# A change to a kernel

A Trainium2 kernel in raw Bass. Each change is traced through the code before it is run; then its result is given, and at the end why.

## The inputs

From the reference program:

~~~python
kernel_name = 'mk_xattn_ffn_d2_seqx_r4_e23bf9'
~~~

The reference program's inputs, by name, type and shape:

~~~text
x: float32 [32, 112, 256]
ctx_1024: float32 [32, 375, 256]
L0_xattn_Wq: float32 [256, 256]
L0_xattn_bq: float32 [256]
L0_xattn_Wk: float32 [256, 256]
L0_xattn_bk: float32 [256]
L0_xattn_Wv: float32 [256, 256]
L0_xattn_bv: float32 [256]
L0_ffn_qweights: int32 [6, 256, 256]
L0_ffn_scales: float32 [6, 256, 16]
L0_ffn_biases: float32 [6, 256]
L0_ffn_lora_a: float32 [6, 32, 256]
L0_ffn_lora_b: float32 [6, 256, 32]
L0_ffn_ln_gamma: float32 [3, 256]
L0_ffn_ln_beta: float32 [3, 256]
L1_xattn_w_q: float32 [256, 256]
L1_xattn_w_kv: float32 [512, 256]
L1_xattn_w_out: float32 [256, 256]
L1_xattn_b_out: float32 [256]
L1_ffn_norm1_w: float32 [256]
L1_ffn_w1: float32 [1024, 256]
L1_ffn_act_scale: float32 [1]
L1_ffn_act_bias: float32 [1]
L1_ffn_norm2_w: float32 [1024]
L1_ffn_w2: float32 [256, 1024]
~~~

## The kernel

This version passes the check below. Parts that the changes do not touch are left out, as marked.

~~~python
from contextlib import ExitStack
import concourse.bass as bass
from concourse import mybir
F32 = mybir.dt.float32
BF16 = mybir.dt.bfloat16
I32 = mybir.dt.int32
ALU = mybir.AluOpType
ACT = mybir.ActivationFunctionType
AX_X = mybir.AxisListType.X
P = 128
ROUND = 12582912.0
def xattn_ffn_kernel(
    nc, x, ctx_1024, L0_xattn_Wq, L0_xattn_bq, L0_xattn_Wk, L0_xattn_bk, L0_xattn_Wv, L0_xattn_bv,
    L0_ffn_qweights, L0_ffn_scales, L0_ffn_biases, L0_ffn_lora_a, L0_ffn_lora_b, L0_ffn_ln_gamma,
    L0_ffn_ln_beta, L1_xattn_w_q, L1_xattn_w_kv, L1_xattn_w_out, L1_xattn_b_out, L1_ffn_norm1_w,
    L1_ffn_w1, L1_ffn_act_scale, L1_ffn_act_bias, L1_ffn_norm2_w, L1_ffn_w2, out,
):
    B, L, D = x.shape
    T = ctx_1024.shape[1]
    KC = D // P
    TC = 3
    TP = T // TC
    H, DH = 16, D // 16
    H8 = P // DH
    AHEAD = 7
    HQ = H // 4
    VW = DH + 1
    NLIN = L0_ffn_qweights.shape[0]
    NBLK = NLIN // 2
    GROUPS = L0_ffn_scales.shape[2]
    R = L0_ffn_lora_a.shape[1]
    GB = 4
    NG = B // GB
    GN = GB * L
    HID = L1_ffn_w1.shape[0]
    HC = HID // P
    SLOTS = 6
    KS = SLOTS * DH
    LN_EPS, RMS_EPS, Q_EPS = 1e-5, 1e-8, 1e-5
    assert TP * TC == T and KS + 3 <= P and NG % 2 == 0 and B % 2 == 0
    kd = nc.dram_tensor("k_parts_dram", [B, 3, DH, H, T], BF16, kind="Internal").ap()
    qd = nc.dram_tensor("q_parts_dram", [3, B, KC, DH, H8, L], BF16, kind="Internal").ap()
    with ExitStack() as ctx:
        def alloc(stack, name, shape, dt=F32):
            return stack.enter_context(nc.sbuf_tensor(name, shape, dt))
        def sb(name, shape, dt=F32):
            return alloc(ctx, name, shape, dt)
        def sem(name):
            return ctx.enter_context(nc.semaphore(name))
# ... lines 50 to 65 left out
        def eb(name, shape, dt=F32):
            return alloc(early, name, shape, dt)
# ... lines 68 to 86 left out
        def b1(name, shape, dt=F32):
            return alloc(s1, name, shape, dt)
# ... lines 89 to 110 left out
        def b2(name, shape, dt=F32):
            return alloc(s2, name, shape, dt)
# ... lines 113 to 124 left out
        def b3(name, shape, dt=F32):
            return alloc(s3, name, shape, dt)
# ... lines 127 to 129 left out
        VPAD = 16
# ... lines 131 to 143 left out
        def b4(name, shape, dt=F32):
            return alloc(s4, name, shape, dt)
# ... lines 146 to 169 left out
        def stage(n, *dims):
            a = v_all[:, at[0]:at[0] + n]
            at[0] += n
            names = "abcd"[:len(dims)]
            if len(dims) < 2:
                return a
            spec = f"p ({' '.join(names)}) -> p {' '.join(names)}"
            return a.rearrange(spec, **{c: v for c, v in zip(names[:-1], dims[:-1])})
# ... lines 178 to 201 left out
        bank = ctx.enter_context(nc.psum_tensor("bank", [P, 8, 512], F32))
        def banks(i, n):
            return bank[:, i:i + n, :].rearrange("p a b -> p (a b)")
# ... lines 205 to 212 left out
        LIN = [banks(4 * s, 2)[0:L, :].rearrange("p (t d) -> p t d", t=GB) for s in range(2)]
        YT = [bank[:, 4 * s + 2:4 * s + 4, 0:GN] for s in range(2)]
# ... lines 215 to 225 left out
        def sems(names):
            return [sem(n) for n in names.split()]
# ... lines 228 to 235 left out
        ENG = ("pe", "act", "dve", "pool", "sp")
        stage_done = {e: sem(f"stage_done_{e}") for e in ENG}
        def stage_end(eng, me, n):
            eng.drain().then_inc(stage_done[me], 1)
            for e in ENG:
                if e != me:
                    eng.wait_ge(stage_done[e], n)
# ... lines 243 to 255 left out
        (c_ones, c_A, c_mx, c_nparts, c_np, c_mT, c_mrow, m_in, c_B, c_P, c_PV, c_pvs, c_FA,
         c_rden, c_on, c_FB, c_oT, c_FC, c_x4, c_stats, c_vaug, c_x3b, c_zeros) = sems(
            "c_ones c_A c_mx c_nparts c_np c_mT c_mrow m_in c_B c_P c_PV c_pvs c_FA "
            "c_rden c_on c_FB c_oT c_FC c_x4 c_stats c_vaug c_x3b c_zeros")
        (g_pre, g_y, g_am, g_cstep, g_sh, g_xq, g_T1, g_xqT, g_M1, g_th, g_uh, g_gh, g_am2, g_ss,
         g_r0, g_r, g_mstep, g_k2, g_d2, g_gq, g_T2, g_hqT, g_M2, g_out, pstep4, g_xr, g_y0, g_hh) = sems(
            "g_pre g_y g_am g_cstep g_sh g_xq g_T1 g_xqT g_M1 g_th g_uh g_gh g_am2 g_ss "
            "g_r0 g_r g_mstep g_k2 g_d2 g_gq g_T2 g_hqT g_M2 g_out pstep4 g_xr g_y0 g_hh")
        out_stored = [sem(f"out_stored{i}") for i in range(2)]
        def row(b):
            return bass.ds(b, 1)
        def apart(eng, passed):
            eng.sem_inc(passed, 1)
        def over_batches(eng, step, tail=0):
            step(0, 0, 0)
            step(1, 1, 0)
            with eng.Fori(0, (B - 2 - tail) // 2) as i:
                step(2 * i + 2, 0, i + 1)
                step(2 * i + 3, 1, i + 1)
            for b in range(B - tail, B):
                step(b, b % 2, b // 2)
        def over_thirds(eng, step):
# ... lines 278 to 287 left out
        def _(sp):
            def attn_w(dst, w):
                sp.dma_start(dst, w.rearrange("(k p) d -> p k d", p=P)).then_inc(ld_attn, 16)
# ... lines 291 to 318 left out
            def everywhere(dst, vec, n):
                sp.dma_start(dst, vec.rearrange("(a n) -> a n", a=1).broadcast_to([P, n])).then_inc(ld_bc, 16)
# ... lines 321 to 329 left out
            def load_ctx(b, par, n):
                if not isinstance(b, int) or b >= 2:
                    sp.wait_ge(a_AT, b - 1)
                sp.dma_start(cnat[par][:, :, :],
                             ctx_1024[row(b)].rearrange("o (c p) d -> p (o c) d", p=TP)).then_inc(ctx_in[par], 16)
            def store_k(b, par, n):
                sp.wait_ge(a_k3, b + 1)
                for s in range(3):
                    for c in range(KC):
                        sp.dma_start(kd[row(b), s, :, c * H8:(c + 1) * H8].rearrange("o d h t -> (o d) h t"),
                                     kp[par][:, s, c]).then_inc(k_stored[par], 16)
# ... lines 341 to 365 left out
            def load_k(b, par):
                at_row = 0
                for part, reps in ((0, 3), (1, 2), (2, 1)):
                    n = reps * DH
                    one = kd[row(b), part].rearrange("o d h t -> (o d) (h t)")
                    sp.dma_start(ks[par][at_row:at_row + n, 0:H * T], one.unsqueeze(0).broadcast_to([reps, DH, H * T])
                                 ).then_inc(k_in[par], 16)
                    at_row += n
            def load_q(b, par):
                at_row = 0
                for parts in (3, 2, 1):
                    n = parts * DH
                    for c in range(KC):
                        sp.dma_start(qs[par][at_row:at_row + n, c * H8 * L:(c + 1) * H8 * L],
                                     qd[0:parts, row(b), c].rearrange("s o d h l -> (s o) d (h l)")).then_inc(q_in[par], 16)
                    at_row += n
            def rows_m(b, par):
                sp.wait_ge(c_mrow, b + 1)
                sp.dma_start(qs[par][KS:KS + 3, 0:H * L].rearrange("p (h l) -> p h l", h=H),
                             mrow[0:3 * H, :]).then_inc(m_in, 16)
# ... lines 386 to 402 left out
            def store_out(b, par, n):
                sp.wait_ge(g_out, b + 1)
                sp.dma_start(out[row(b)].rearrange("o l d -> (o l) d"), ot4[par][:, :]).then_inc(out_stored[par], 16)
            over_batches(sp, store_out)
            for par in range(2):
                sp.wait_ge(out_stored[par], 16 * (B // 2))
        @block.gpsimd
        def _(pool):
# ... lines 411 to 444 left out
            def split_k(b, par, n):
                pool.wait_ge(a_kr, b + 1)
                apart(pool, passed_pool)
                pool.tensor_copy(kp[par][:, 1], kr[:, :, :]).then_inc(a_k2, 1)
                pool.wait_ge(a_k2, b + 1)
                pool.tensor_tensor(kp[par][:, 2], kr[:, :, :], kp[par][:, 1], ALU.subtract).then_inc(a_k3, 1)
# ... lines 451 to 460 left out
            def root(i, k, s):
                e = 5 * i + k + 1
                pool.wait_ge(f_mv[s], e)
                apart(pool, passed_pool)
                pool.tensor_scalar(ve2[s][:, :], mv2[s][:, :, 1], LN_EPS, None, ALU.add).then_inc(f_ve[s], 1)
                pool.wait_ge(f_ve[s], e)
                pool.tensor_tensor(rs2[s][:, :], ve2[s][:, :], mhalf[0:L, 0:GB], ALU.pow).then_inc(f_rs[s], 1)
            def roots(i, more):
                root(i, 0, 1)
                root(i, 1, 1)
                for k in range(2, NBLK + 2):
                    root(i, k, 0)
                    root(i, k, 1)
                if more:
                    root(i + 1, 0, 0)
                    root(i + 1, 1, 0)
# ... lines 477 to 480 left out
            roots(NG // 2 - 1, False)
            stage_end(pool, "pool", 3)
            def lay_v(b, par, n):
                if not isinstance(b, int) or b >= 3:
                    pool.wait_ge(c_PV, 12 * (b - 2))
                pool.tensor_copy(vaug[par][:, :, 0:H * VW].rearrange("p c (h w) -> p c h w", w=VW)[:, :, :, 0:DH],
                                 v_view[0:TP, row(b), :].rearrange("p o (c h w) -> p (o c) h w", c=TC, w=DH)
                                 ).then_inc(c_vaug, 1)
                x_row = xs[:, row(b), :].rearrange("p o d -> p (o d)")
                pool.tensor_tensor(x_row, x_row, bout_bc[0:L, :], ALU.add).then_inc(c_x3b, 1)
            for b in range(3):
                lay_v(b, b, 0)
            with pool.Fori(0, (B - 3) // 3) as i:
                for m in range(3):
                    lay_v(3 * i + 3 + m, m, i)
            for b in range(B - B % 3, B):
                lay_v(b, b % 3, 0)
            stage_end(pool, "pool", 4)
            steps = [0]
            def link(ins):
                steps[0] += 1
                ins.then_inc(pstep4, 1)
                pool.wait_ge(pstep4, steps[0])
            link(pool.tensor_scalar(t4[:, :], mv4[:, :, 1], LN_EPS, None, ALU.add))
            link(pool.tensor_tensor(rs4[:, :], t4[:, :], mhalf[0:L, :], ALU.pow))
            link(pool.tensor_tensor(t4[:, :], mv4[:, :, 1], rs4[:, :], ALU.mult))
            link(pool.tensor_tensor(t4[:, :], t4[:, :], rs4[:, :], ALU.mult))
            link(pool.tensor_scalar(t4[:, :], t4[:, :], RMS_EPS, None, ALU.add))
            link(pool.tensor_tensor(rr4[:, :], t4[:, :], mhalf[0:L, :], ALU.pow))
            link(pool.tensor_tensor(sc4[:, :], rs4[:, :], rr4[:, :], ALU.mult))
            link(pool.tensor_tensor(t4[:, :], mv4[:, :, 0], sc4[:, :], ALU.mult))
            link(pool.tensor_scalar(nms4[:, :], t4[:, :], -1.0, None, ALU.mult))
            pool.tensor_scalar(fw[:, :], wmean[:, :], 1.0 / 127.0, None, ALU.mult).then_inc(g_pre, 1)
            def rms_x(b, par):
                if not isinstance(b, int) or b >= 1:
                    pool.wait_ge(g_y, b)
                if not isinstance(b, int) or b >= 2:
                    pool.wait_ge(g_sh, b - 1)
                pool.tensor_tensor(xr4[:, :], xs[:, row(b), :].rearrange("p o d -> p (o d)"),
                                   sc4[:, row(b)].broadcast_to([L, D]), ALU.mult).then_inc(g_xr, 1)
                pool.wait_ge(g_xr, b + 1)
                pool.tensor_tensor(y4[par][:, :], xr4[:, :], nms4[:, row(b)].broadcast_to([L, D]),
                                   ALU.add).then_inc(g_y0, 1)
                pool.wait_ge(g_y0, b + 1)
                pool.tensor_tensor(y4[par][:, :], y4[par][:, :], n1_bc[0:L, :], ALU.mult).then_inc(g_y, 1)
            def hidden(b, par):
                pool.wait_ge(g_ss, b + 1)
                apart(pool, passed_pool)
                pool.tensor_scalar(am4[par][:, 4:5], am4[par][:, 3:4], 1.0 / HID, RMS_EPS, ALU.mult, ALU.add).then_inc(g_r0, 1)
                pool.wait_ge(g_r0, b + 1)
                pool.tensor_tensor(am4[par][:, 5:6], am4[par][:, 4:5], mhalf[0:L, 0:1], ALU.pow).then_inc(g_r, 1)
            def step4(b, par, n):
                if not isinstance(b, int) or b < B - 2:
                    rms_x(b + 2, par)
                hidden(b, par)
            pool.wait_ge(ld_norm, 32)
            rms_x(0, 0)
            rms_x(1, 1)
            over_batches(pool, step4, tail=2)
        @block.scalar
        def _(act):
            job = [0]
            def leave(dst, src, bias=None):
                act.wait_ge(w_job, job[0] + 1)
                if bias is None:
                    act.activation(dst, src, ACT.Copy).then_inc(w_evac, 1)
                else:
                    act.activation(dst, src, ACT.Copy, bias=bias).then_inc(w_evac, 1)
                job[0] += 1
            def jb():
                return bank[:, job[0] % 8, :]
            leave(Aqk[:, :, :], jb().rearrange("p (k d) -> p k d", k=KC))
            leave(wr_bc[:, :], jb()[:, 0:D])
            leave(cq[:, :], jb()[:, 0:KC])
            leave(bqbk[:, :], jb()[:, 0:1])
            for dst in (wvT0, wk1T, wv1T, wq1T, woT):
                leave(dst[:, :, :], jb().rearrange("p (k d) -> p k d", k=KC))
            for i in range(NLIN // 2):
                leave(lbT[0:R, 2 * i:2 * i + 2], jb()[0:R, :].rearrange("p (k d) -> p k d", k=2))
            for i in range(NLIN):
                leave(wffT[:, i], jb().rearrange("p (k d) -> p k d", k=KC))
            act.wait_ge(ld_w12, 32)
            act.activation(wjunk, rw1.rearrange("p k d -> p (k d)"), ACT.Abs, accum_out=wabs[:, 0:1]).then_inc(wabs_ready, 1)
            act.wait_ge(wabs_ready, 1)
            act.activation(wjunk, rw2.rearrange("p k d -> p (k d)"), ACT.Abs, accum_out=wabs[:, 1:2]).then_inc(wabs_ready, 1)
            for k in range(KC):
                for half in range(2):
                    leave(w1T[:, k, half * 512:(half + 1) * 512], jb(), bias=-ROUND)
            for c in range(0, HC, 2):
                leave(w2T[:, c:c + 2, :], jb().rearrange("p (k d) -> p k d", k=2), bias=-ROUND)
            stage_end(act, "act", 1)
            def att_out(b, par):
                act.wait_ge(a_AT, b + 1)
                act.activation(atT[:, :, :], AT1, ACT.Copy).then_inc(a_ATs, 1)
            def step1(b, par, n):
                act.wait_ge(a_T, b + 1)
                act.activation(ctxT[:, 1, :], KT1[:, 1, :], ACT.Copy).then_inc(a_ctxT1, 1)
                if not isinstance(b, int) or b >= 1:
                    att_out(b - 1, 1 - par)
                act.wait_ge(a_bias, b + 1)
                act.activation(pr[:, :], S1, ACT.Exp, bias=ebias[:, :], accum_out=psum_row[:, :]).then_inc(a_P, 1)
                act.wait_ge(a_K, b + 1)
                if not isinstance(b, int) or b >= 2:
                    act.wait_ge(k_stored[par], 96 * n)
                act.activation(kp[par][:, 0], KT1, ACT.Copy).then_inc(a_k1, 1)
                act.wait_ge(a_V, b + 1)
                act.activation(v_view[0:TP, row(b), :].rearrange("p o n -> p (o n)"), V1, ACT.Copy).then_inc(a_Vs, 1)
            over_batches(act, step1)
            att_out(B - 1, 1)
            stage_end(act, "act", 2)
            def plain(i, k, s, dst):
                act.wait_ge(f_T[s], 5 * i + k + 1)
                act.activation(dst[s][:, :, :], YT[s], ACT.Copy).then_inc(f_yT[s], 1)
            def gelu(i, k, s):
                act.wait_ge(f_T[s], 5 * i + k + 2)
                for c in range(KC):
                    last = act.activation(yT[s][:, c, :], YT[s][:, c, :], ACT.Gelu,
                                          bias=bcol[:, k, c:c + 1], scale=gcol[:, k, c:c + 1])
                last.then_inc(f_yT[s], 1)
            def q_first(i, s):
                act.wait_ge(q_free, i + 1)
                act.wait_ge(f_q[s], i + 1)
                act.activation(qp[s][:, 0], YT[s], ACT.Copy, scale=DH ** -0.5).then_inc(f_qa[s], 1)
            def q_second(i, s):
                act.wait_ge(f_qb[s], 2 * i + 1)
                act.activation(qp[s][:, 1], qr[:, :, :], ACT.Copy).then_inc(f_qa[s], 1)
            def turn2(i, more):
                plain(i, 0, 1, hT)
                for k in range(NBLK):
                    gelu(i, k, 0)
                    gelu(i, k, 1)
                plain(i, NBLK + 1, 0, yT)
                q_first(i, 0)
                q_second(i, 0)
                plain(i, NBLK + 1, 1, yT)
                if more:
                    plain(i + 1, 0, 0, hT)
                q_first(i, 1)
                q_second(i, 1)
            plain(0, 0, 0, hT)
            with act.Fori(0, NG // 2 - 1) as i:
                turn2(i, True)
            turn2(NG // 2 - 1, False)
            stage_end(act, "act", 3)
            def exps(b, u):
                act.wait_ge(c_B, 12 * b + u + 1)
                if not isinstance(b, int) or 12 * b + u >= 4:
                    act.wait_ge(c_PV, 12 * b + u - 3)
                act.activation(pT[:, u % 4, :], B3[u % 3][0:TP], ACT.Exp).then_inc(c_P, 1)
            def pv_out(b):
                act.wait_ge(c_PV, 12 * b + 12)
                act.activation(pvs[:, :, :], PV3, ACT.Copy).then_inc(c_pvs, 1)
            def o_out(b):
                act.wait_ge(c_FB, b + 1)
                act.activation(oT[:, :, :], OT3, ACT.Copy).then_inc(c_oT, 1)
            def m_out(b):
                act.wait_ge(c_mT, b + 1)
                act.activation(mrow[:, :], M3, ACT.Copy).then_inc(c_mrow, 1)
            def step3(b, par, n):
                if not isinstance(b, int) or b >= 1:
                    pv_out(b - 1)
                for u in range(12):
                    exps(b, u)
                    if u == 3 and (not isinstance(b, int) or b >= 1):
                        o_out(b - 1)
                    if u == 10 and (not isinstance(b, int) or b < B - 1):
                        m_out(b + 1)
            m_out(0)
            over_thirds(act, step3)
            pv_out(B - 1)
            o_out(B - 1)
            stage_end(act, "act", 4)
            def relu(b, par):
                act.wait_ge(g_M1, b + 1)
                act.activation(th[par][:, :], H4[par], ACT.Relu, scale=am4[par][:, 2:3]).then_inc(g_th, 1)
                act.wait_ge(g_th, b + 1)
                act.activation(uh[par][:, :], th[par][:, :], ACT.Square).then_inc(g_uh, 1)
            def squares(b, par):
                act.wait_ge(g_hh, b + 1)
                act.activation(sq4[:, :], th[par][:, :], ACT.Square, accum_out=am4[par][:, 3:4]).then_inc(g_ss, 1)
            def shift_up(b, par):
                act.wait_ge(g_k2, b + 1)
                act.activation(uh[par][:, :], gh[par][:, :], ACT.Identity, scale=am4[par][:, 6:7],
                               bias=roundc[0:L, :]).then_inc(g_d2, 1)
            def xq_out(b, par):
                act.wait_ge(g_T1, b + 1)
                act.activation(xqT[:, :, :], XT4, ACT.Copy, bias=-ROUND).then_inc(g_xqT, 1)
            def hq_out(b, par):
                act.wait_ge(g_T2, b + 1)
                act.activation(hqT[:, :, :].rearrange("p (a c) l -> p a (c l)", a=2), HT4, ACT.Copy, bias=-ROUND).then_inc(g_hqT, 1)
            def step4(b, par, n):
                later = not isinstance(b, int) or b >= 1
                relu(b, par)
                if later:
                    shift_up(b - 1, 1 - par)
                squares(b, par)
                if later:
                    hq_out(b - 1, 1 - par)
                if not isinstance(b, int) or b < B - 1:
                    xq_out(b + 1, 1 - par)
            xq_out(0, 0)
            over_batches(act, step4, tail=2)
            shift_up(B - 1, 1)
            hq_out(B - 1, 1)
        @block.vector
        def _(dve):
            chain = [0]
            def link(ins):
                chain[0] += 1
                ins.then_inc(dstep, 1)
                dve.wait_ge(dstep, chain[0])
            dve.wait_ge(ld_attn, 80)
            for k in range(KC):
                last = dve.tensor_copy(bk_bc[:, k, :], bkc[:, k:k + 1].broadcast_to([P, P]))
            last.then_inc(bk_ready, 1)
            dve.wait_ge(ld_x, 64)
            for b in range(B):
                dve.bn_stats(bst[:, b, :], xs[:, b, :]).then_inc(dstep, 1)
            chain[0] += B
            for b in range(B):
                dve.wait_ge(dstep, b + 1)
                dve.bn_aggr(mvx[:, b, :], bst[:, b, :]).then_inc(mvx_ready, 1)
            dve.wait_ge(ld_ffq, 16 * NLIN)
            dve.wait_ge(ld_ffs, 16 * (2 * NLIN + 2 + 3 * NBLK))
            for i in range(NLIN):
                link(dve.tensor_scalar(deq[:, i], rqi[:, i], 1.0 / 7.5, -1.0, ALU.mult, ALU.add))
                for k in range(KC):
                    last = dve.tensor_tensor(
                        deq[:, i, k].rearrange("p (g n) -> p g n", g=GROUPS),
                        deq[:, i, k].rearrange("p (g n) -> p g n", g=GROUPS),
                        rsc[:, i, k].unsqueeze(2).broadcast_to([P, GROUPS, D // GROUPS]), ALU.mult)
                last.then_inc(deq_ready, 1)
            link(dve.tensor_copy(b1p[0:1, 0], rb1[0:1]))
            link(dve.tensor_tensor(rb1r[0:1], rb1[0:1], b1p[0:1, 0], ALU.subtract))
            link(dve.tensor_copy(b1p[0:1, 1], rb1r[0:1]))
            link(dve.tensor_tensor(b1p[0:1, 2], rb1r[0:1], b1p[0:1, 1], ALU.subtract))
            dve.memset(b1parts[:, :, :], 0.0).then_inc(b1p_ready, 3)
            dve.wait_ge(wabs_sum, 1)
            link(dve.tensor_scalar(wmean[:, :], bank[:, 2, 0:2], 1.0 / (HID * D), Q_EPS, ALU.mult, ALU.max))
            link(dve.reciprocal(wscale, wmean[:, :]))
            for j, w in enumerate((rw1, rw2)):
                w = w.rearrange("p k d -> p (k d)")
                link(dve.tensor_scalar(w, w, wscale[:, j:j + 1], ROUND, ALU.mult, ALU.add))
                dve.tensor_scalar(w, w, ROUND + 1.0, ROUND - 1.0, ALU.min, ALU.max).then_inc(wtern_ready, 1)
            stage_end(dve, "dve", 1)
            def x2(b, par):
                dve.wait_ge(a_O, b + 1)
                dve.wait_ge(a_xbv, b + 1)
                dve.wait_ge(a_rinv, b + 1)
                dve.scalar_tensor_tensor(xs[:, row(b), :].rearrange("p o d -> p (o d)"), O1, rinv[:, :],
                                         xbv[par][:, :], ALU.mult, ALU.add).then_inc(a_x2, 1)
            def step1(b, par, n):
                dve.wait_ge(a_T, b + 1)
                dve.tensor_copy(xnT[:, :, :], XT1).then_inc(a_xnT, 1)
                dve.tensor_copy(ctxT[:, 0, :], KT1[:, 0, :]).then_inc(a_ctxT0, 1)
                dve.wait_ge(a_xn, b + 1)
# ... lines 737 to 760 left out
                dve.tensor_copy(prT[:, :, :], PT1).then_inc(a_PTs, 1)
            over_batches(dve, step1)
            x2(B - 1, 1)
            stage_end(dve, "dve", 2)
# ... lines 765 to 774 left out
            def norm(e, s, tile):
                dve.wait_ge(f_mv[s], e + 1)
                dve.wait_ge(f_rs[s], e + 1)
                for t in range(GB):
                    last = dve.tensor_scalar(yn[s][:, t, :], tile(t), mv2[s][:, t, 0:1], rs2[s][:, t:t + 1],
                                             ALU.subtract, ALU.mult)
                last.then_inc(f_yn[s], 1)
            def norm_rows(i, k, s):
                def tile(t):
                    return xs[:, row((2 * i + s) * GB + t), :].rearrange("p o d -> p (o d)")
                stats(5 * i + k, s, tile)
                norm(5 * i + k, s, tile)
            def norm_lin(i, k, s):
                def tile(t):
                    return LIN[s][:, t, :]
                def ready(t):
                    dve.wait_ge(f_lin1[s], 4 * (3 * i + k) + t // 2 * 2 + 2)
                stats(5 * i + k + 1, s, tile, ready)
                norm(5 * i + k + 1, s, tile)
            def residual(i, k, s):
                dve.wait_ge(f_lin2[s], 3 * i + k + 1)
                for c in range(KC):
                    last = dve.scalar_tensor_tensor(hT[s][:, c, :], YT[s][:, c, :], b2col[:, k, c:c + 1],
                                                    hT[s][:, c, :], ALU.add, ALU.add)
                last.then_inc(f_h[s], 1)
            def x3(i, s):
                group = xs[:, bass.ds((2 * i + s) * GB, GB), :]
                dve.wait_ge(f_hT[s], i + 1)
                dve.tensor_tensor(group, LIN[s], group, ALU.add).then_inc(f_x3[s], 1)
                dve.wait_ge(f_x3[s], i + 1)
                apart(dve, passed_dve)
                norm_rows(i, NBLK + 1, s)
            def q_left(i, s):
                dve.wait_ge(f_qb[1 - s], 2 * i + 2 * s)
                dve.wait_ge(f_qa[s], 2 * i + 1)
                for c in range(KC):
                    last = dve.scalar_tensor_tensor(qr[:, c, :], YT[s][:, c, :], DH ** -0.5, qp[s][:, 0, c],
                                                    ALU.mult, ALU.subtract)
                last.then_inc(f_qb[s], 1)
            def q_third(i, s):
                dve.wait_ge(f_qa[s], 2 * i + 2)
                dve.tensor_tensor(qp[s][:, 2], qr[:, :, :], qp[s][:, 1], ALU.subtract).then_inc(f_qb[s], 1)
            def turn2(i, more):
                norm_rows(i, 0, 1)
                norm_lin(i, 0, 1)
                for k in range(NBLK):
                    residual(i, k, 0)
                    if k < NBLK - 1:
                        norm_lin(i, k + 1, 0)
                    else:
                        x3(i, 0)
                    residual(i, k, 1)
# ... lines 827 to 830 left out
                q_third(i, 0)
                if more:
                    norm_rows(i + 1, 0, 0)
                q_left(i, 1)
                q_third(i, 1)
                if more:
                    norm_lin(i + 1, 0, 0)
            norm_rows(0, 0, 0)
# ... lines 839 to 858 left out
            def maxima(b, h):
                dve.wait_ge(c_A, 16 * b + h + 1)
                dve.tensor_reduce(nm[:, h:h + 1], A3[h % 3][0:L], AX_X, ALU.max, negate=True).then_inc(c_mx, 1)
# ... lines 862 to 870 left out
            def norm_o(b):
                f3 = F3.rearrange("p g (j n) -> p (g j) n", j=4)
                dve.wait_ge(c_FA, b + 1)
                dve.reciprocal(rden[:, :], f3[:, :, DH]).then_inc(c_rden, 1)
                dve.wait_ge(c_rden, b + 1)
                dve.tensor_tensor(on[:, :].rearrange("p (h d) -> p h d", h=H), f3[:, :, 0:DH],
                                  rden[:, :].unsqueeze(2).broadcast_to([L, H, DH]), ALU.mult).then_inc(c_on, 1)
            def x4(b):
                dve.wait_ge(c_FC, b + 1)
                dve.wait_ge(c_x3b, b + 1)
                x_row = xs[:, row(b), :].rearrange("p o d -> p (o d)")
                dve.tensor_tensor(x_row, O3, x_row, ALU.add).then_inc(c_x4, 1)
            def stats4(b):
                dve.wait_ge(c_x4, b + 1)
                apart(dve, passed_dve)
                dve.bn_stats(bs3[:, :], xs[:, row(b), :].rearrange("p o d -> p (o d)")).then_inc(c_stats, 1)
            def aggregate4(b):
                dve.wait_ge(c_stats, 2 * b + 1)
                apart(dve, passed_dve)
                dve.bn_aggr(mv3[:, :], bs3[:, :]).then_inc(c_stats, 1)
            def keep4(b):
                dve.wait_ge(c_stats, 2 * b + 2)
                dve.tensor_copy(mv4[:, row(b), :].rearrange("p o d -> p (o d)"), mv3[:, :])
            def step3(b, par, n):
                later = not isinstance(b, int) or b >= 1
                last = (par + 2) % 3
                for k in range(H):
                    if k < H - AHEAD:
                        if not isinstance(b, int) or b < B - 1:
                            maxima(b + 1, k + AHEAD)
                    elif not isinstance(b, int) or b < B - 2:
                        maxima(b + 2, k - (H - AHEAD))
                    if later and k == 1:
                        norm_o(b - 1)
                    if later and k == 5:
                        x4(b - 1)
                    if later and k == 10:
                        stats4(b - 1)
                    if later and k == 11:
                        aggregate4(b - 1)
                    if later and k == 12:
                        keep4(b - 1)
                    if k == H - AHEAD - 1 and (not isinstance(b, int) or b < B - 1):
                        parts_m(b + 1)
            for h in range(H):
                maxima(0, h)
            parts_m(0)
            for h in range(AHEAD):
                maxima(1, h)
            over_thirds(dve, step3)
            norm_o(B - 1)
            x4(B - 1)
            stats4(B - 1)
            aggregate4(B - 1)
            keep4(B - 1)
            stage_end(dve, "dve", 4)
            dve.wait_ge(g_pre, 1)
            dve.wait_ge(ld_norm, 32)
            dve.memset(roundc[:, :], ROUND)
            def clip(dst, src, sig):
                dve.tensor_scalar(dst, src, ROUND + 127.0, ROUND - 128.0, ALU.min, ALU.max).then_inc(sig, 1)
            def activate(b, par):
                dve.wait_ge(g_uh, b + 1)
                dve.tensor_scalar(th[par][:, :], uh[par][:, :], asc[0:L, :], abi[0:L, :],
                                  ALU.mult, ALU.add).then_inc(g_hh, 1)
            def max_x(b, par):
                dve.wait_ge(g_y, b + 1)
                dve.tensor_reduce(am4[par][:, 0:1], y4[par][:, :], AX_X, ALU.max, apply_absolute_value=True).then_inc(g_am, 1)
            def factor_x(b, par):
                dve.wait_ge(g_am, b + 1)
                dve.tensor_scalar(am4[par][:, 8:9], am4[par][:, 0:1], Q_EPS, 1.0 / 127.0, ALU.max, ALU.mult).then_inc(g_cstep, 1)
            def factors_x(b, par):
                dve.wait_ge(g_cstep, 2 * b + 1)
                dve.reciprocal(am4[par][:, 1:2], am4[par][:, 8:9]).then_inc(g_cstep, 1)
                dve.tensor_scalar(am4[par][:, 2:3], am4[par][:, 0:1], Q_EPS, fw[0:L, 0:1], ALU.max, ALU.mult)
            def round_x(b, par):
                dve.wait_ge(g_cstep, 2 * b + 2)
                dve.tensor_scalar(yw4[:, :], y4[par][:, :], am4[par][:, 1:2], ROUND, ALU.mult, ALU.add).then_inc(g_sh, 1)
            def clip_x(b, par):
                dve.wait_ge(g_sh, b + 1)
                clip(xq4[:, :], yw4[:, :], g_xq)
            def weigh_h(b, par):
                dve.wait_ge(g_hh, b + 1)
                dve.tensor_tensor(gh[par][:, :], th[par][:, :], n2_bc[0:L, :], ALU.mult).then_inc(g_gh, 1)
            def max_h(b, par):
                dve.wait_ge(g_gh, b + 1)
                dve.tensor_reduce(am4[par][:, 9:10], gh[par][:, :], AX_X, ALU.max, apply_absolute_value=True).then_inc(g_am2, 1)
            def factors_h(b, par):
                a = am4[par]
                dve.wait_ge(g_am2, b + 1)
                dve.wait_ge(g_r, b + 1)
                dve.tensor_scalar(a[:, 10:11], a[:, 9:10], a[:, 5:6], Q_EPS, ALU.mult, ALU.max).then_inc(g_mstep, 1)
                dve.wait_ge(g_mstep, 3 * b + 1)
                dve.tensor_scalar(a[:, 11:12], a[:, 10:11], 1.0 / 127.0, None, ALU.mult).then_inc(g_mstep, 1)
                dve.tensor_scalar(a[:, 7:8], a[:, 10:11], fw[0:L, 1:2], None, ALU.mult)
                dve.wait_ge(g_mstep, 3 * b + 2)
                dve.reciprocal(a[:, 12:13], a[:, 11:12]).then_inc(g_mstep, 1)
                dve.wait_ge(g_mstep, 3 * b + 3)
                dve.tensor_scalar(a[:, 6:7], a[:, 12:13], a[:, 5:6], None, ALU.mult).then_inc(g_k2, 1)
            def clip_h(b, par):
                dve.wait_ge(g_d2, b + 1)
                clip(hq4[:, :], uh[par][:, :], g_gq)
            def result(b, par):
                dve.wait_ge(g_M2, b + 1)
                dve.scalar_tensor_tensor(ot4[par][:, :], Y4, am4[par][:, 7:8], xs[:, row(b), :].rearrange("p o d -> p (o d)"),
                                         ALU.mult, ALU.add).then_inc(g_out, 1)
            def step4(b, par, n):
                m = 1 - par
                later = not isinstance(b, int) or b >= 1
                more = not isinstance(b, int) or b < B - 1
                if more:
                    max_x(b + 1, m)
                activate(b, par)
                if more:
                    factor_x(b + 1, m)
                weigh_h(b, par)
                if more:
                    factors_x(b + 1, m)
                if later:
                    clip_h(b - 1, m)
                if more:
                    round_x(b + 1, m)
                max_h(b, par)
                if more:
                    clip_x(b + 1, m)
                if later:
                    if not isinstance(b, int) or b >= 3:
                        dve.wait_ge(out_stored[m], 16 * (n if par else n - 1))
                    result(b - 1, m)
                factors_h(b, par)
            max_x(0, 0)
            factor_x(0, 0)
            factors_x(0, 0)
            round_x(0, 0)
            clip_x(0, 0)
            step4(0, 0, 0)
            step4(1, 1, 0)
            step4(2, 0, 1)
            step4(3, 1, 1)
            with dve.Fori(0, (B - 6) // 2) as i:
                step4(2 * i + 4, 0, i + 2)
                step4(2 * i + 5, 1, i + 2)
            step4(B - 2, 0, B // 2 - 1)
            step4(B - 1, 1, B // 2 - 1)
            clip_h(B - 1, 1)
            dve.wait_ge(out_stored[1], 16 * (B // 2 - 1))
            result(B - 1, 1)
        @block.tensor
        def _(pe):
            mm = pe.matmul
            job = [0]
            def jb():
                if job[0] >= 8:
                    pe.wait_ge(w_evac, job[0] - 7)
                return bank[:, job[0] % 8, :]
            def done(ins):
                ins.then_inc(w_job, 1)
                job[0] += 1
            def over_rows(o, lhs, rhs):
                for k in range(KC):
                    last = mm(o, lhs(k), rhs(k), start=(k == 0), stop=(k == KC - 1))
                return last
            pe.wait_ge(id_made, 1)
            pe.wait_ge(ld_attn, 80)
            o = jb()
            for m in range(KC):
                last = over_rows(o[:, m * D:(m + 1) * D], lambda k: rWq[:, k, m * P:(m + 1) * P], lambda k: rWk[:, k, :])
            done(last)
            o = jb()
            pe.wait_ge(bk_ready, 1)
            done(over_rows(o[:, 0:D], lambda k: bk_bc[:, k, :], lambda k: rWq[:, k, :]))
            o = jb()
            for m in range(KC):
                last = over_rows(o[:, m:m + 1], lambda k: rWk[:, k, m * P:(m + 1) * P], lambda k: bqc[:, k:k + 1])
            done(last)
            o = jb()
            done(over_rows(o[:, 0:1], lambda k: bk_bc[:, k, :], lambda k: bqc[:, k:k + 1]))
            def transposed(w):
                o = jb()
                for k in range(KC):
                    for m in range(KC):
                        last = pe.transpose(o[:, k * D + m * P:k * D + (m + 1) * P], w[:, m, k * P:(k + 1) * P], ident[:, :])
                done(last)
            transposed(rWv)
            pe.wait_ge(ld_w1x, 96)
            transposed(rwkv1[:, 0:KC])
            transposed(rwkv1[:, KC:2 * KC])
            transposed(rwq1)
            transposed(rwo1)
            pe.wait_ge(ld_ffs, 16 * (2 * NLIN + 2 + 3 * NBLK))
            for i in range(0, NLIN, 2):
                o = jb()
                for j in range(2):
                    for m in range(KC):
                        last = pe.transpose(o[0:R, j * D + m * P:j * D + (m + 1) * P], rlb[:, i + j, m, :], ident[:, :])
                done(last)
            lora_jobs = job[0]
# ... lines 1068 to 1108 left out
            def attend(b, par):
                pe.wait_ge(a_PTs, b + 1)
                for k in range(KC):
                    for c in range(TC):
                        last = mm(AT1[:, k, :], cnat[par][:, c, k * P:(k + 1) * P], prT[:, c, :],
                                  start=(c == 0), stop=(c == TC - 1))
                last.then_inc(a_AT, 1)
            def project(b):
                pe.wait_ge(a_ATs, b + 1)
                if not isinstance(b, int) or b >= 1:
                    pe.wait_ge(a_x2, b)
                over_rows(O1, lambda k: atT[:, k, :], lambda k: wvT0[:, k, :]).then_inc(a_O, 1)
            def step1(b, par, n):
                turn_in(b, par, n)
                later = not isinstance(b, int) or b >= 1
                if later:
                    attend(b - 1, 1 - par)
                pe.wait_ge(a_xnT, b + 1)
                for m in range(KC):
                    last = over_rows(QT1[:, m, :], lambda k: Aqk[:, k, m * P:(m + 1) * P], lambda k: xnT[:, k, :])
                last.then_inc(a_Q, 1)
                if later:
                    project(b - 1)
                pe.wait_ge(a_ctxT0, b + 1)
# ... lines 1133 to 1137 left out
                last.then_inc(a_K, 1)
                if later:
                    pe.wait_ge(a_Vs, b)
                for c in range(TC):
# ... lines 1142 to 1146 left out
                last.then_inc(a_PT, 1)
            over_batches(pe, step1)
            attend(B - 1, 1)
            project(B - 1)
            stage_end(pe, "pe", 2)
            def turn(i, k, s):
                pe.wait_ge(f_yn[s], 5 * i + k + 1)
                for c in range(KC):
                    for t in range(GB):
                        last = pe.transpose(YT[s][:, c, t * L:(t + 1) * L], yn[s][:, t, c * P:(c + 1) * P], ident[0:L, 0:L])
                last.then_inc(f_T[s], 1)
            def first_linear(i, k, s):
                if k == 0:
                    pe.wait_ge(f_yT[s], 5 * i + 1)
                else:
                    pe.wait_ge(f_h[s], 3 * i + k)
                for t in range(GB):
# ... lines 1164 to 1168 left out
            def second_linear(i, k, s):
                pe.wait_ge(f_yT[s], 5 * i + k + 2)
                for m in range(KC):
                    last = over_rows(YT[s][:, m, :], lambda c: wffT[:, 2 * k + 1, c, m * P:(m + 1) * P], lambda c: yT[s][:, c, :])
                last.then_inc(f_lin2[s], 1)
            def turn_back(i, s):
                pe.wait_ge(f_h[s], 3 * i + NBLK)
                for t in range(GB):
                    for c in range(KC):
                        last = pe.transpose(LIN[s][:, t, c * P:(c + 1) * P], hT[s][:, c, t * L:(t + 1) * L], ident[:, :])
                last.then_inc(f_hT[s], 1)
            def query(i, s):
                pe.wait_ge(f_yT[s], 5 * i + NBLK + 2)
                for m in range(KC):
                    last = over_rows(YT[s][:, m, :], lambda c: wq1T[:, c, m * P:(m + 1) * P], lambda c: yT[s][:, c, :])
                last.then_inc(f_q[s], 1)
            def turn2(i, more):
                turn(i, 0, 1)
                turn(i, 1, 0)
                first_linear(i, 0, 1)
                for k in range(NBLK):
                    second_linear(i, k, 0)
                    turn(i, k + 1, 1)
                    if k < NBLK - 1:
                        first_linear(i, k + 1, 0)
                    else:
                        turn_back(i, 0)
                    second_linear(i, k, 1)
# ... lines 1197 to 1201 left out
                turn(i, NBLK + 1, 1)
                if more:
                    turn(i + 1, 0, 0)
                query(i, 1)
                if more:
                    first_linear(i + 1, 0, 0)
            turn(0, 0, 0)
# ... lines 1209 to 1223 left out
            def turn_m(b):
                pe.wait_ge(c_np, b + 1)
                pe.transpose(M3, npart[:, :], identb[0:L, 0:L]).then_inc(c_mT, 1)
# ... lines 1227 to 1250 left out
            def fin_rows(b):
                pe.wait_ge(c_pvs, b + 1)
                if not isinstance(b, int) or b >= 1:
                    pe.wait_ge(c_x4, b)
                pe.wait_ge(c_mrow, b + 2 if not isinstance(b, int) else min(b + 2, B))
                for g in range(HQ):
                    last = pe.transpose(F3[:, g, :], pvs[:, g, :], ident[:, :])
                last.then_inc(c_FA, 1)
            def fin_turn(b):
                pe.wait_ge(c_on, b + 1)
                for k in range(KC):
                    last = pe.transpose(OT3[:, k, :], on[:, k * P:(k + 1) * P], ident[0:L, 0:L])
                last.then_inc(c_FB, 1)
            def fin_project(b):
                pe.wait_ge(c_oT, b + 1)
                over_rows(O3, lambda k: oT[:, k, :], lambda k: woT[:, k, :]).then_inc(c_FC, 1)
            def step3(b, par, n):
                later = not isinstance(b, int) or b >= 1
                heads = [(b + 1, (par + 1) % 3, n + (par == 2), h) for h in range(AHEAD, H)]
                if isinstance(b, int) and b == B - 1:
# ... lines 1271 to 1273 left out
                for g in range(HQ + 1):
                    for c in range(TC):
                        if g < HQ:
                            scores(b, par, g, c)
                        if heads:
                            scores_for_max(*heads.pop(0))
                        if g > 0:
                            weigh(b, par, g - 1, c)
                        if later and (g, c) == (0, 1):
                            fin_rows(b - 1)
                        if later and (g, c) == (1, 0):
                            fin_turn(b - 1)
                        if later and (g, c) == (1, 2):
                            fin_project(b - 1)
                        if (g, c) == (3, 1) and (not isinstance(b, int) or b < B - 1):
                            turn_m(b + 1)
                if heads:
                    scores_for_max(*heads.pop(0))
            pe.wait_ge(c_ones, 1)
            for h in range(H):
                scores_for_max(0, 0, 0, h)
            turn_m(0)
            for h in range(AHEAD):
                scores_for_max(1, 1, 0, h)
            over_thirds(pe, step3)
            fin_rows(B - 1)
            fin_turn(B - 1)
            fin_project(B - 1)
            stage_end(pe, "pe", 4)
            def in_turn(b):
                pe.wait_ge(g_xq, b + 1)
                for k in range(KC):
                    last = pe.transpose(XT4[:, k, :], xq4[:, k * P:(k + 1) * P], ident[0:L, 0:L])
                last.then_inc(g_T1, 1)
            def in_product(b, par):
                pe.wait_ge(g_xqT, b + 1)
                for half in range(2):
                    last = over_rows(H4[par][:, half * 512:(half + 1) * 512], lambda k: xqT[:, k, :],
                                     lambda k: w1T[:, k, half * 512:(half + 1) * 512])
                last.then_inc(g_M1, 1)
            def out_turn(b):
                pe.wait_ge(g_gq, b + 1)
                for c in range(HC):
                    last = pe.transpose(HT4[:, c // 4, (c % 4) * L:(c % 4 + 1) * L], hq4[:, c * P:(c + 1) * P], ident[0:L, 0:L])
                last.then_inc(g_T2, 1)
            def out_product(b):
                pe.wait_ge(g_hqT, b + 1)
                if not isinstance(b, int) or b >= 1:
                    pe.wait_ge(g_out, b)
                for c in range(HC):
                    last = mm(Y4, hqT[:, c, :], w2T[:, c, :], start=(c == 0), stop=(c == HC - 1))
                last.then_inc(g_M2, 1)
            def step4(b, par, n):
                later = not isinstance(b, int) or b >= 1
                more = not isinstance(b, int) or b < B - 1
                if later:
                    out_turn(b - 1)
                    out_product(b - 1)
                if more:
                    in_turn(b + 1)
                    in_product(b + 1, 1 - par)
            in_turn(0)
            in_product(0, 0)
            over_batches(pe, step4, tail=2)
            out_turn(B - 1)
            out_product(B - 1)
_INS = ['x', 'ctx_1024', 'L0_xattn_Wq', 'L0_xattn_bq', 'L0_xattn_Wk', 'L0_xattn_bk', 'L0_xattn_Wv', 'L0_xattn_bv',
        'L0_ffn_qweights', 'L0_ffn_scales', 'L0_ffn_biases', 'L0_ffn_lora_a', 'L0_ffn_lora_b', 'L0_ffn_ln_gamma',
        'L0_ffn_ln_beta', 'L1_xattn_w_q', 'L1_xattn_w_kv', 'L1_xattn_w_out', 'L1_xattn_b_out', 'L1_ffn_norm1_w',
        'L1_ffn_w1', 'L1_ffn_act_scale', 'L1_ffn_act_bias', 'L1_ffn_norm2_w', 'L1_ffn_w2']
def kernel(**inputs):
    import numpy as _np
    import concourse.bacc as _bacc
    from concourse import mybir as _mybir
    from concourse.bass_utils import run_bass_kernel_spmd as _run
    nc = _bacc.Bacc("TRN2", target_bir_lowering=False, num_devices=1)
    arrays, args = {}, []
    for name in _INS:
        a = _np.ascontiguousarray(inputs[name])
        arrays[f"in_{name}_dram"] = a
        args.append(nc.dram_tensor(f"in_{name}_dram", a.shape, _mybir.dt.from_np(a.dtype), kind="ExternalInput").ap())
    shape = tuple(inputs["x"].shape)
    out = nc.dram_tensor("out_0_dram", shape, _mybir.dt.float32, kind="ExternalOutput").ap()
    xattn_ffn_kernel(nc, *args, out)
    r = _run(nc, [arrays], core_ids=[0])
    return r.results[0]["out_0_dram"]
~~~

## The check

Each version is built for the chip and then run in the instruction-level simulator with its race detector on. The run must end, and the outputs must be finite and agree with the reference within bounds. A version can fail by a data race, a semaphore race, a deadlock, NaN or inf, wrong values, a read of memory that it has not written, or a refusal by the build. The simulator fills memory that was never written with NaN and refuses most reads of bytes that still belong to an earlier tile.

## Change 1, to the kernel above

~~~diff
--- before.py
+++ after.py
@@ -530,13 +530,14 @@
                 pool.wait_ge(g_r0, b + 1)
                 pool.tensor_tensor(am4[par][:, 5:6], am4[par][:, 4:5], mhalf[0:L, 0:1], ALU.pow).then_inc(g_r, 1)
             def step4(b, par, n):
-                if not isinstance(b, int) or b < B - 2:
-                    rms_x(b + 2, par)
+                if not isinstance(b, int) or b < B - 3:
+                    rms_x(b + 3, 1 - par)
                 hidden(b, par)
             pool.wait_ge(ld_norm, 32)
             rms_x(0, 0)
             rms_x(1, 1)
-            over_batches(pool, step4, tail=2)
+            rms_x(2, 0)
+            over_batches(pool, step4, tail=4)
         @block.scalar
         def _(act):
             job = [0]
@@ -653,6 +654,7 @@
             def relu(b, par):
                 act.wait_ge(g_M1, b + 1)
                 act.activation(th[par][:, :], H4[par], ACT.Relu, scale=am4[par][:, 2:3]).then_inc(g_th, 1)
+            def square(b, par):
                 act.wait_ge(g_th, b + 1)
                 act.activation(uh[par][:, :], th[par][:, :], ACT.Square).then_inc(g_uh, 1)
             def squares(b, par):
@@ -662,26 +664,27 @@
                 act.wait_ge(g_k2, b + 1)
                 act.activation(uh[par][:, :], gh[par][:, :], ACT.Identity, scale=am4[par][:, 6:7],
                                bias=roundc[0:L, :]).then_inc(g_d2, 1)
-            def xq_out(b, par):
+            def xq_out(b):
                 act.wait_ge(g_T1, b + 1)
                 act.activation(xqT[:, :, :], XT4, ACT.Copy, bias=-ROUND).then_inc(g_xqT, 1)
-            def hq_out(b, par):
+            def hq_out(b):
                 act.wait_ge(g_T2, b + 1)
                 act.activation(hqT[:, :, :].rearrange("p (a c) l -> p a (c l)", a=2), HT4, ACT.Copy, bias=-ROUND).then_inc(g_hqT, 1)
             def step4(b, par, n):
-                later = not isinstance(b, int) or b >= 1
                 relu(b, par)
-                if later:
+                square(b, par)
+                if not isinstance(b, int) or b >= 1:
                     shift_up(b - 1, 1 - par)
+                if not isinstance(b, int) or b < B - 1:
+                    xq_out(b + 1)
+                if not isinstance(b, int) or b >= 2:
+                    hq_out(b - 2)
                 squares(b, par)
-                if later:
-                    hq_out(b - 1, 1 - par)
-                if not isinstance(b, int) or b < B - 1:
-                    xq_out(b + 1, 1 - par)
-            xq_out(0, 0)
+            xq_out(0)
             over_batches(act, step4, tail=2)
+            hq_out(B - 2)
             shift_up(B - 1, 1)
-            hq_out(B - 1, 1)
+            hq_out(B - 1)
         @block.vector
         def _(dve):
             chain = [0]
@@ -946,8 +949,10 @@
             def round_x(b, par):
                 dve.wait_ge(g_cstep, 2 * b + 2)
                 dve.tensor_scalar(yw4[:, :], y4[par][:, :], am4[par][:, 1:2], ROUND, ALU.mult, ALU.add).then_inc(g_sh, 1)
-            def clip_x(b, par):
+            def clip_x(b):
                 dve.wait_ge(g_sh, b + 1)
+                if not isinstance(b, int) or b >= 1:
+                    dve.wait_ge(g_T1, b)
                 clip(xq4[:, :], yw4[:, :], g_xq)
             def weigh_h(b, par):
                 dve.wait_ge(g_hh, b + 1)
@@ -969,49 +974,50 @@
                 dve.tensor_scalar(a[:, 6:7], a[:, 12:13], a[:, 5:6], None, ALU.mult).then_inc(g_k2, 1)
             def clip_h(b, par):
                 dve.wait_ge(g_d2, b + 1)
+                if not isinstance(b, int) or b >= 1:
+                    dve.wait_ge(g_T2, b)
                 clip(hq4[:, :], uh[par][:, :], g_gq)
             def result(b, par):
                 dve.wait_ge(g_M2, b + 1)
                 dve.scalar_tensor_tensor(ot4[par][:, :], Y4, am4[par][:, 7:8], xs[:, row(b), :].rearrange("p o d -> p (o d)"),
                                          ALU.mult, ALU.add).then_inc(g_out, 1)
             def step4(b, par, n):
-                m = 1 - par
-                later = not isinstance(b, int) or b >= 1
-                more = not isinstance(b, int) or b < B - 1
-                if more:
-                    max_x(b + 1, m)
+                more = not isinstance(b, int) or b < B - 2
                 activate(b, par)
                 if more:
-                    factor_x(b + 1, m)
+                    max_x(b + 2, par)
                 weigh_h(b, par)
                 if more:
-                    factors_x(b + 1, m)
-                if later:
-                    clip_h(b - 1, m)
+                    factor_x(b + 2, par)
+                if not isinstance(b, int) or b >= 1:
+                    clip_h(b - 1, 1 - par)
                 if more:
-                    round_x(b + 1, m)
+                    factors_x(b + 2, par)
                 max_h(b, par)
                 if more:
-                    clip_x(b + 1, m)
-                if later:
-                    if not isinstance(b, int) or b >= 3:
-                        dve.wait_ge(out_stored[m], 16 * (n if par else n - 1))
-                    result(b - 1, m)
+                    round_x(b + 2, par)
+                if not isinstance(b, int) or b >= 2:
+                    if not isinstance(b, int) or b >= 4:
+                        dve.wait_ge(out_stored[par], 16 * (n - 1))
+                    result(b - 2, par)
+                if more:
+                    clip_x(b + 2)
                 factors_h(b, par)
-            max_x(0, 0)
-            factor_x(0, 0)
-            factors_x(0, 0)
-            round_x(0, 0)
-            clip_x(0, 0)
-            step4(0, 0, 0)
-            step4(1, 1, 0)
-            step4(2, 0, 1)
-            step4(3, 1, 1)
+            for b in range(2):
+                max_x(b, b)
+                factor_x(b, b)
+                factors_x(b, b)
+                round_x(b, b)
+                clip_x(b)
+            for b in range(4):
+                step4(b, b % 2, b // 2)
             with dve.Fori(0, (B - 6) // 2) as i:
                 step4(2 * i + 4, 0, i + 2)
                 step4(2 * i + 5, 1, i + 2)
             step4(B - 2, 0, B // 2 - 1)
             step4(B - 1, 1, B // 2 - 1)
+            dve.wait_ge(out_stored[0], 16 * (B // 2 - 1))
+            result(B - 2, 0)
             clip_h(B - 1, 1)
             dve.wait_ge(out_stored[1], 16 * (B // 2 - 1))
             result(B - 1, 1)
@@ -1324,17 +1330,17 @@
                     last = mm(Y4, hqT[:, c, :], w2T[:, c, :], start=(c == 0), stop=(c == HC - 1))
                 last.then_inc(g_M2, 1)
             def step4(b, par, n):
-                later = not isinstance(b, int) or b >= 1
-                more = not isinstance(b, int) or b < B - 1
-                if later:
-                    out_turn(b - 1)
-                    out_product(b - 1)
-                if more:
+                if not isinstance(b, int) or b < B - 1:
                     in_turn(b + 1)
                     in_product(b + 1, 1 - par)
+                if not isinstance(b, int) or b >= 2:
+                    out_product(b - 2)
+                if not isinstance(b, int) or b >= 1:
+                    out_turn(b - 1)
             in_turn(0)
             in_product(0, 0)
             over_batches(pe, step4, tail=2)
+            out_product(B - 2)
             out_turn(B - 1)
             out_product(B - 1)
 _INS = ['x', 'ctx_1024', 'L0_xattn_Wq', 'L0_xattn_bq', 'L0_xattn_Wk', 'L0_xattn_bk', 'L0_xattn_Wv', 'L0_xattn_bv',
~~~

### Trace

1. The diff, hunk by hunk.
- Pool `step4`: `rms_x(b + 3, 1 - par)` replaces `rms_x(b + 2, par)`, with a third prologue call and `tail=4`. Touches xr4, y4, g_y, g_sh.
- ACT `relu` is split into `relu` and `square` (th, uh, g_th, g_uh), called back to back.
- ACT `step4` order is now relu(b), square(b), shift_up(b-1), xq_out(b+1), hq_out(b-2), squares(b). The tail gains hq_out(B-2).
- DVE `clip_x` gains a wait on g_T1 and `clip_h` a wait on g_T2. These touch xq4 and hq4.
- DVE `step4`: the x chain runs two batches ahead, and result runs two behind (am4, y4, yw4, ot4, out_stored). The prologue handles batches 0 and 1, and the tail adds result(B-2).
- PE `step4` order is now in_turn(b+1), in_product(b+1), out_product(b-2), out_turn(b-1), with a new tail out_product(B-2). Touches XT4, H4, HT4, Y4.

2. Pool indices. `over_batches(..., tail=4)` runs steps 0 and 1, then `(B-6)//2` loop trips whose largest b is B-5, then B-4 to B-1. The loop's last call is rms_x(B-2), and step B-4 makes rms_x(B-1, 1). Each batch is made once, with the right parity, since B is even.

3. Is y4 free when rms_x(b+3) writes it? It waits for `g_sh` at b+2, so round_x(b+1), the last reader of that parity, is done. rms_x(2, 0) waits g_sh 1, and round_x(0) in the DVE prologue supplies it. xr4 is guarded by `pool.wait_ge(g_y, b)`.

4. xq4, XT4 and xqT. clip_x(b+2) overwrites xq4, last read by in_turn(b+1). The added `dve.wait_ge(g_T1, b)`, with argument b+2, needs b+2 transposes, which closes it. in_turn(b+1) overwrites XT4 after in_product(b), which waited g_xqT b+1. xq_out(b+1) overwrites xqT after relu(b) waited g_M1 b+1, so in_product(b) is complete.

5. H4 parity. in_product(b+1) writes the buffer read by relu(b-1). Its g_xqT b+2 comes from xq_out(b+1), which stands behind relu(b) and relu(b-1) on ACT's strict FIFO; relu(b-1) is also confirmed by square(b-1)'s `act.wait_ge(g_th, b + 1)`.

6. hq4, HT4, hqT and Y4. clip_h(b-1) waits g_T2 b-1, so out_turn(b-2) has read hq4. out_turn(b-1) comes after out_product(b-2), whose g_hqT wait of b-1 says HT4 was read. hq_out(b-2) waits g_T2 b-1; out_turn(b-2) stands on PE behind out_product(b-3), and the Trainium skill's TensorE page says matmuls complete in program order, so hqT is free. Y4 has `pe.wait_ge(g_out, b)`. The bank definitions of XT4, HT4, H4 and Y4 are left out.

7. Output slots. At b=4, n=2, result(2, 0) waits out_stored[0] at 16, that is store 0. For general b, n-1 stores of that parity precede it. result(B-2, 0) waits 16*(B/2-1), counting stores 0 to B-4. No later store on that semaphore can be in flight before this result, so the count is unambiguous.

8. th and am4. relu(b) overwrites th[par], last read on DVE by weigh_h(b-2). g_M1 b+1 follows clip_x(b), which runs in DVE step b-2 after weigh_h(b-2). am4 column 2 is rewritten by factors_x(b+2) after activate(b) waited g_uh b+1, so relu(b) has read it. Column 7 is rewritten by factors_h(b) behind its wait on g_mstep 3b+1, whose increment sits on a DVE instruction issued after result(b-2).

9. gh: weigh_h(b) overwrites what shift_up(b-2) read. DVE already waited g_d2 b-1 in clip_h(b-2), one step before, so this is ordered.

10. uh: is `uh[par]` free when square(b) writes it? Its previous contents are those of shift_up(b-2), read by `clip(hq4[:, :], uh[par][:, :], g_gq)` in clip_h(b-2). Parities match, so it is the same buffer. square's own wait is only g_th, from ACT itself. relu(b)'s wait is g_M1 b+1.
In the old PE order, step b-1 ran out_turn(b-2), with `pe.wait_ge(g_gq, b + 1)`, before in_turn(b) and in_product(b). g_M1 b+1 therefore implied that clip_h(b-2) had finished. The new PE step b-1 runs in_turn(b) and in_product(b) first, and out_turn(b-2) last. That implied edge is gone.

11. Does another path replace it? Take b=2.
- PE step 1: in_turn(2) waits g_xq 3, from clip_x(2) in DVE step 0. in_product(2) waits g_xqT 3, from xq_out(2) in ACT step 1. PE step 0 has no out_turn.
- ACT step 1: relu(1), square(1), shift_up(0), xq_out(2), no hq_out, squares(1). squares(1) waits g_hh 2, set by activate(1).
- DVE step 1: activate(1), max_x(3), weigh_h(1), factor_x(3), then clip_h(0). So g_hh 2 is raised before clip_h(0), and nothing later in that DVE step is awaited by ACT before square(2).
- ACT step 2: relu(2) waits g_M1 3, and square(2) writes uh[0].
No wait here needs g_gq 1 or anything after clip_h(0).

12. A middle trip, b=10: ACT's waits up to square(10) are g_k2 9, g_T1 11, g_T2 8 through hq_out(7), g_hh 10 and g_M1 11. g_T2 8 reaches only clip_h(7). PE before in_product(10) has waited g_gq only through out_turn(7), that is 8, and g_out 6. clip_h(8), which raises g_gq 9, is in none of them. g_hh 10 comes from activate(9), ahead of clip_h(8) in its step. The write and the read of uh[0] are unordered on every trip from b=2, and the last step, b=B-1 against clip_h(B-3), is alike.

13. Deadlock check. DVE step b's result(b-2) needs PE out_product(b-2), which needs hq_out(b-2) in ACT step b; that needs out_turn(b-2) from PE step b-1 and clip_h(b-2) from DVE step b-1. xq_out(b+1) needs clip_x(b+1) from DVE step b-1. shift_up(b-1) needs factors_h(b-1), also in step b-1. max_x(b+2) needs rms_x(b+2) from Pool step b-1. All edges point backwards or within a step without a cycle. In the tail, result(B-2) precedes clip_h(B-1), and out_product(B-2) precedes out_turn(B-1), which is consistent.

14. Weighing. Indices, counts and progress hold. The one fault is ACT's Square write into `uh[par]` against DVE's clip_h read two batches earlier, whose ordering rested on PE's former order. In time the clip may often finish first, so values could come out right, but no semaphore chain orders the pair, and the race detector should report it first at square(2) against clip_h(0). The forecast is a data race.

Verdict before the run: it fails with a data race (chance of passing: 8 in 100).

### Result

The version failed with a data race.

~~~text
RaceCondition: Single-core race (core 0)
WRITE(uh0) without proper synchronization with prior op READ(uh0) which is DVE instruction #1989, but this WRITE is only synchronized with DVE instructions through #1985.
Prior Instruction I-3652 : DVE TensorScalarPtr wait:S[g_d2]>=1 out=[dt.float32@hq4_set:[[1024, 112], [1, 1024]]] in=[dt.float32@uh0_set:[[1024, 112], [1, 1024]], 12583039, 12582784] op0=AluOpType.min reverse0=False op1=AluOpType.max reverse1=False apply_transpose=False is_tensor_scalar_addr=False is_scalar_tensor_tensor=False is_tensor_tensor_scan=False negate_second_output=False  update:S[g_gq]++1
Current Instruction I-1765 : ACT Activation wait:S[g_th]>=R[Activation_tmp_1760] out=[dt.float32@uh0_set:[[1024, 112], [1, 1024]]] in=[dt.float32@th0_set:[[1024, 112], [1, 1024]], 0, 1, 0] func=ActivationFunctionType.Square  update:S[g_uh]++1
~~~

## Trying a fix

Steps 10 to 12 found this fault: I-1765 is `square` writing `uh0`, and I-3652 is `clip_h` reading it as DVE #1989, while ACT is synchronized only through #1985. Before each Square from batch 2 on, ACT must wait for `g_gq` to count clip_h(b-2).

~~~diff
--- before.py
+++ after.py
@@ -656,4 +656,6 @@
                 act.activation(th[par][:, :], H4[par], ACT.Relu, scale=am4[par][:, 2:3]).then_inc(g_th, 1)
             def square(b, par):
+                if not isinstance(b, int) or b >= 2:
+                    act.wait_ge(g_gq, b - 1)
                 act.wait_ge(g_th, b + 1)
                 act.activation(uh[par][:, :], th[par][:, :], ACT.Square).then_inc(g_uh, 1)
~~~

`g_gq` at b-1 counts clip_h(0) through clip_h(b-2), so the last read of `uh[par]` is finished. The next increment needs shift_up(b-1), which follows this wait on ACT, so the count is exact. clip_h(b-2) sits in DVE step b-1 and needs only shift_up(b-2) and out_turn(b-3), both earlier, so no cycle forms. The remaining risk is a second race that the first one hid, perhaps in a left-out PSUM view; the other printed buffers appear ordered. Chance of passing: 88 in 100.

The patched version passed the check.

The run confirms that the new wait orders the pair and that no other race or deadlock is reported; the patched version was not run on a chip. The patch cures the fault. It gives up the overlap of `square(b)` with `clip_h(b-2)`. The cause's "must" is too strong: a wait of ACT for `g_T2` at b-1 before the Square would order the pair too, since `out_turn(b-2)` waits for `g_gq` at b-1. "Needs only" is false: `clip_h(b-2)` also stands behind `activate(b-1)` and `max_x(b+1)`, which wait for `g_uh` and `g_y`.

## Why change 1 failed

The deciding rule is that of the Trainium skill's architecture overview: engines run in parallel and are ordered by semaphores alone. Before the change, PE's wait for `g_gq` in `out_turn` stood ahead of `in_product`, so the `g_M1` wait in `relu` also covered the clip. A chip has the same missing edge, so the clip could read new Square results there; not run.

The trace in hindsight. The forecast of a data race was right, and for the real cause. Steps 10 to 12 decided it, and they hold, the count for b=10 included. The bank layouts of XT4, H4, HT4 and Y4 are left out, as step 6 said for its part. The pass of the patched version supports steps 2 to 9 and 13 in the simulator: it reports no second race and no deadlock.

To carry over. When the order of blocks on one engine is changed in a pipeline, list every wait that used to stand before each moved increment. Then check which buffer reuse on another engine relied on those waits through it.
